# A change to a kernel

A Trainium2 kernel in raw Bass. Each change is traced through the code before it is run; then its result is given, and at the end why.

## The inputs

From the reference program:

~~~python
kernel_name = 'mk_adaln_attn_ffn_d1_seqx_r4_b869f1'
~~~

The reference program's inputs, by name, type and shape:

~~~text
x: float32 [32, 64, 256]
cond_256: float32 [32, 64]
L0_cond_rms_w: float32 [256]
L0_cond_wg_W: float32 [256, 8]
L0_cond_wg_b: float32 [8]
L0_cond_gg_W: float32 [64, 8]
L0_cond_gg_b: float32 [8]
L0_cond_W1: float32 [8, 256, 512]
L0_cond_b1: float32 [8, 512]
L0_cond_W2: float32 [8, 512, 512]
L0_cond_b2: float32 [8, 512]
L0_cond_W3: float32 [8, 512, 256]
L0_cond_b3: float32 [8, 256]
L0_attn_Wq: float32 [256, 1024]
L0_attn_bq: float32 [1024]
L0_attn_Wk: float32 [256, 1024]
L0_attn_bk: float32 [1024]
L0_attn_Wv: float32 [256, 1024]
L0_attn_bv: float32 [1024]
L0_attn_Wo: float32 [1024, 256]
L0_attn_bo: float32 [256]
L0_cond2_Wqkv: float32 [768, 256]
L0_cond2_bqkv: float32 [768]
L0_cond2_Wout: float32 [256, 256]
L0_cond2_bout: float32 [256]
L0_cond2_Wc1: float32 [256, 320]
L0_cond2_bc1: float32 [256]
L0_cond2_Wc2: float32 [16, 256]
L0_cond2_bc2: float32 [16]
L0_cond2_We1: float32 [256, 64]
L0_cond2_be1: float32 [256]
L0_cond2_We2: float32 [256, 256]
L0_cond2_be2: float32 [256]
L0_cond2_ln_g: float32 [256]
L0_cond2_ln_b: float32 [256]
L0_ffn_weight: float32 [256, 256]
L0_ffn_bias: float32 [256]
L0_ffn_delta_w: float32 [256, 8]
L0_ffn_delta_act: float32 [1]
~~~

## The kernel

This version passes the check below. Parts that the changes do not touch are left out, as marked.

~~~python
from contextlib import ExitStack
import numpy as np
import concourse.bass as bass
from concourse import mybir
F32 = mybir.dt.float32
BF16 = mybir.dt.bfloat16
I32 = mybir.dt.int32
ALU = mybir.AluOpType
ACT = mybir.ActivationFunctionType
X = mybir.AxisListType.X
P = 128
BATCH, SEQ, HID, COND = 32, 64, 256, 64
TOK = BATCH * SEQ
TT = TOK // P
KH = HID // P
EXP, MID, TOPK = 8, 512, 2
KM = MID // P
SLOT_TILES = (TOPK * TOK + EXP * (P - 1)) // P
H1, D1 = 16, 64
C1 = H1 * D1 // P
H2, D2 = 16, 16
C2 = H2 * D2 // P
PAIR = 2 * D2
HALF = H1 // 2
GATE_PAD = 32
BLK = 32
NBLK = HID // BLK
LN2 = float(np.log(2.0))
FI = 0.3 * 0.7
RMS_EPS, LN_EPS, MOD_EPS = 1e-6, 1e-5, 1e-8
TINY, FP4_MAX = 1e-30, 6.0
ROUND = 1.5 * 2.0 ** 22
NEG = -3.0e38
EXPONENT = 0x7F800000
COLS = dict(rms=KH, wg=KH * EXP, b1=EXP * KM, b2=EXP * KM, bq=C1, bk=C1, bq2=C2, bk2=2 * C2, wc2=KH * H2, pe=KH * SEQ)
ROWS = dict(bo=HID, bout=HID, bffn=HID, bc2=H2, delta=1)
HALF_ROWS = dict(bv=HALF * D1, bv2=HALF * D2)
SETUP_ROWS = dict(be2=HID, ln_g=HID, ln_b=HID)
AUG = dict(cond=BATCH, gg=EXP, wc1=HID, we1=HID)
AUG_K = COND + 2
def offsets(fields):
    out, at = {}, 0
    for name, width in fields.items():
        out[name] = (at, at + width)
        at += width
    return out, at
def l2_slot(g, odd, r):
    return 8 * (g % 2) + 4 * (g // 2) + 2 * odd + r
def exists(t, n):
    return not isinstance(t, int) or 0 <= t < n
def later(t):
    return not isinstance(t, int) or t > 0
class Steps:
    def __init__(self, engine, sem, base=0):
        self.engine, self.sem, self.base, self.n = engine, sem, base, 0
    def __call__(self, instruction):
        instruction.then_inc(self.sem, 1)
        self.n += 1
        self.engine.wait_ge(self.sem, self.base + self.n)
def build(nc, t_in, out):
    ctx = ExitStack()
    with ctx:
        sb = lambda name, shape, dt=F32: ctx.enter_context(nc.sbuf_tensor(name, shape, dt))
        sem = lambda name: ctx.enter_context(nc.semaphore(name))
        dram = lambda name, shape, dt: nc.dram_tensor(name, shape, dt, kind="Internal").ap()
        expert_out = dram("expert_out", (SLOT_TILES * P, HID), F32)
        arena = sb("arena", [P, EXP * 4096])
        L1_SIZE = KH * H1 * D1
        l1_weights = sb("l1_weights", [P, 4 * L1_SIZE])
        wq, wk, wv, wo = (l1_weights[:, n * L1_SIZE:(n + 1) * L1_SIZE].rearrange("p (k n) -> p k n", k=k)
                          for n, k in enumerate((KH, KH, KH, C1)))
        col_off, col_n = offsets(COLS)
        cols = sb("cols", [P, col_n])
        row_off, row_n = offsets(ROWS)
        rows = sb("rows", [P, row_n])
        half_off, half_n = offsets(HALF_ROWS)
        half_rows = sb("half_rows", [P, half_n])
        aug_off, aug_n = offsets(AUG)
        aug = sb("aug", [AUG_K, aug_n])
        b3 = sb("b3", [P, EXP * HID])
        field_t = sb("field_t", [P, TT, P])
        wffn = sb("wffn", [P, KH, HID])
        ident = sb("ident", [P, P])
        before = sb("before", [P, P], BF16)
        ones = sb("ones", [P, P], BF16)
        causal = sb("causal", [P, SEQ])
        weight_of = sb("weight_of", [P, TOPK, TT])
        slot_of = sb("slot_of", [P, TOPK, TT], I32)
        slot_tok = sb("slot_tok", [P, SLOT_TILES], I32)
        tile_expert = sb("tile_expert", [1, SLOT_TILES], I32)
        act_inv = sb("act_inv", [P, 2])
        maskb = sb("maskb", [P, TT * EXP], BF16)
        xg = sb("xg", [P, HID])
        xg_t = sb("xg_t", [P, KH, P])
        h1 = sb("h1", [P, MID])
        h1_t = sb("h1_t", [P, KM, P])
        h2 = sb("h2", [P, MID])
        h2_t = sb("h2_t", [P, KM, P])
        y = sb("y", [P, HID])
        col = lambda name: cols[:, col_off[name][0]:col_off[name][1]]
        row = lambda name: rows[:, row_off[name][0]:row_off[name][1]]
        half_row = lambda name: half_rows[:, half_off[name][0]:half_off[name][1]]
        part = lambda name, k: aug[0:k, aug_off[name][0]:aug_off[name][1]]
        W1_AT, W2_AT, W3_AT, E_SIZE = 0, KH * MID, KH * MID + KM * MID, 4096
        class Region:
            def __init__(self, buffer, at, end):
                self.buffer, self.at, self.end = buffer, at, end
            def __call__(self, *shape, parts=P):
                n = int(np.prod(shape))
                assert self.at + n <= self.end
                ap = self.buffer[0:parts, self.at:self.at + n]
                self.at += n
                if len(shape) == 2:
                    ap = ap.rearrange("p (a b) -> p a b", b=shape[1])
                if len(shape) == 3:
                    ap = ap.rearrange("p (a b c) -> p a b c", b=shape[1], c=shape[2])
                return ap
        SETUP_FROM = 3
        r = Region(arena, SETUP_FROM * E_SIZE, EXP * E_SIZE)
        x_t = r(KH, TOK)
        sq_t = r(KH, TOK)
# ... lines 122 to 162 left out
        srow = lambda name: setup_rows[0:BATCH, set_off[name][0]:set_off[name][1]]
        r = Region(arena, 0, EXP * E_SIZE)
        wq2, wk2, wv2 = r(KH, HID), r(KH, 2 * HID), r(KH, HID)
        wc1 = r(KH, HID)
# ... lines 167 to 186 left out
        ps = ctx.enter_context(nc.psum_tensor("ps", [P, 8, 512], F32))
# ... lines 188 to 211 left out
        fp_ps = sem("fp_ps")
        fvar_set = sem("fvar_set")
        froot_set = sem("froot_set")
        fp_set = sem("fp_set")
        ft_ps = sem("ft_ps")
        ft_set = sem("ft_set")
        falog_ps = sem("falog_ps")
        falog_set = sem("falog_set")
        faexp_set = sem("faexp_set")
        fa_set = sem("fa_set")
        fat_ps = sem("fat_ps")
        tanh_set = sem("tanh_set")
        pow_set = sem("pow_set")
        wq_set = sem("wq_set")
        wqt_ps = sem("wqt_ps")
        setup_done = sem("setup_done")
        arena_free = sem("arena_free")
        field_set = sem("field_set")
        x_gathered = sem("x_gathered")
        xt_ps = sem("xt_ps")
        xt_set = sem("xt_set")
        l1_ps = sem("l1_ps")
        h1_set = sem("h1_set")
        h1t_ps = sem("h1t_ps")
        h1t_set = sem("h1t_set")
        l2_ps = sem("l2_ps")
        h2_set = sem("h2_set")
        h2t_ps = sem("h2t_ps")
        h2t_set = sem("h2t_set")
        y_ps = sem("y_ps")
        y_set = sem("y_set")
        y_stored = sem("y_stored")
        l2w_loaded = sem("l2w_loaded")
        y_gathered = sem("y_gathered")
        x_tile = sem("x_tile")
        m_set = sem("m_set")
        mt_ps = sem("mt_ps")
# ... lines 249 to 287 left out
        xqt_set = sem("xqt_set")
        f_ps = sem("f_ps")
        fin_set = sem("fin_set")
        stored = sem("stored")
        cols_loaded = sem("cols_loaded")
        aug_loaded = sem("aug_loaded")
        b3_loaded = sem("b3_loaded")
        gatew_set = sem("gatew_set")
        squared = sem("squared")
        gatet_set = sem("gatet_set")
        gatetok_ps = sem("gatetok_ps")
        hot_set = sem("hot_set")
        ids_ps = sem("ids_ps")
        ids_set = sem("ids_set")
        a_set = sem("a_set")
        v2_zeroed = sem("v2_zeroed")
        block = ctx.enter_context(nc.Block())
        SMALL = 5
        SIDE_STEPS = 8
        @block.sync
        def _(sp):
            sp.dma_start(cols[:, :], t_in["cols"]).then_inc(cols_loaded, 16)
            sp.dma_start(x_t, t_in["x_t"].rearrange("(k p) n -> p k n", p=P)).then_inc(xt_loaded, 16)
            sp.dma_start(aug[:, :], t_in["aug"]).then_inc(aug_loaded, 16)
            sp.dma_start(rows[:, :], t_in["rows"].to_broadcast([P, row_n])).then_inc(small_loaded, 16)
            for half in range(2):
                sp.dma_start(half_rows[half * SEQ:(half + 1) * SEQ, :],
                             t_in["half_rows"][half:half + 1, :].to_broadcast([SEQ, half_n])).then_inc(small_loaded, 16)
            sp.dma_start(setup_rows, t_in["setup_rows"].to_broadcast([P, set_n])).then_inc(small_loaded, 16)
            sp.dma_start(we2, t_in["we2_t"].rearrange("(k p) n -> p k n", p=P)).then_inc(small_loaded, 16)
            sp.dma_start(w_raw, t_in["ffn_w"].rearrange("(k p) n -> p k n", p=P)).then_inc(ffn_loaded, 16)
            sp.dma_start(w_delta, t_in["ffn_dw"].rearrange("(k p) n -> p k n", p=P)).then_inc(ffn_loaded, 16)
            def expert(e):
                at = e * E_SIZE
                for name, off, k, n in (("w1", W1_AT, KH, MID), ("w2", W2_AT, KM, MID), ("w3", W3_AT, KM, HID)):
                    sp.dma_start(arena[:, at + off:at + off + k * n].rearrange("p (k n) -> p k n", n=n),
                                 t_in[name][e].rearrange("(k p) n -> p k n", p=P)).then_inc(moe_loaded, 16)
            for e in range(EXP):
                if e == 0:
                    expert(e)
                    sp.dma_start(b3[:, :], t_in["b3"].to_broadcast([P, EXP * HID])).then_inc(b3_loaded, 16)
                    continue
                sp.wait_ge(moe_loaded, 48 * e)
                if e == SETUP_FROM:
                    sp.wait_ge(arena_free, 1)
                expert(e)
            sp.wait_ge(setup_done, 1)
            for dst, name in ((wq, "wq"), (wk, "wk"), (wv, "wv"), (wo, "wo")):
                sp.dma_start(dst[:, :, :], t_in[name].rearrange("(k p) n -> p k n", p=P)).then_inc(w1_loaded, 16)
            sp.wait_ge(y_ps, SLOT_TILES)
            for dst, name in ((wq2, "wq2"), (wk2, "wk2"), (wv2, "wv2"), (wc1, "wc1"), (wout2, "wout2")):
                sp.dma_start(dst, t_in[name].rearrange("(k p) n -> p k n", p=P)).then_inc(l2w_loaded, 16)
            sp.dma_start(x_in, t_in["x"][0:P, :]).then_inc(x_tile, 16)
            with sp.Fori(0, TT - 1) as t:
                sp.wait_ge(x1_set, t + 1)
                sp.dma_start(x_in, t_in["x"][bass.ds((t + 1) * P, P), :]).then_inc(x_tile, 16)
                sp.wait_ge(fin_set, t + 1)
                sp.dma_start(out[bass.ds(t * P, P), :], fin).then_inc(stored, 16)
            sp.wait_ge(fin_set, TT)
            sp.dma_start(out[(TT - 1) * P:TT * P, :], fin).then_inc(stored, 16)
            sp.wait_ge(stored, 16 * (TT + 1))
        @block.gpsimd
        def _(pool):
            pool.memset(ident[:, :], 0.0).then_inc(ident_set, 1)
            pool.memset(causal[:, :], 1.0).then_inc(ident_set, 1)
            pool.memset(before[:, :], 1.0).then_inc(ident_set, 1)
            pool.memset(ones[:, :], 1.0).then_inc(consts_set, 1)
            for table, pattern, cm in ((iota_m8, [[0, TT], [1, EXP]], 0), (tile_start, [[P, SLOT_TILES]], 0),
                                       (iota_lo, [[1, P]], 0), (iota_hi, [[1, SLOT_TILES]], 0),
                                       (iota_row, [[0, TOPK], [1, TT]], 0), (iota_p, [[0, 1]], 1)):
                pool.iota(table, pattern=pattern, base=-EXP if table is iota_m8 else 0, channel_multiplier=cm,
                          allow_small_or_imprecise_dtypes=True).then_inc(consts_set, 1)
            pool.wait_ge(ident_set, 3)
            pool.affine_select(out=ident[:, :], in_=ident[:, :], compare_op=ALU.not_equal, fill=1.0, base=0,
                               pattern=[[-1, P]], channel_multiplier=1).then_inc(consts_set, 1)
            pool.affine_select(out=before[:, :], in_=before[:, :], compare_op=ALU.is_gt, fill=0.0, base=0,
                               pattern=[[1, P]], channel_multiplier=-1).then_inc(consts_set, 1)
            pool.wait_ge(consts_set, 9)
            for half in range(2):
                if half:
                    pool.wait_ge(mask_set, 1)
                part_ = causal[half * SEQ:(half + 1) * SEQ, :]
                pool.affine_select(out=part_, in_=part_, compare_op=ALU.is_ge, fill=0.0, base=0,
                                   pattern=[[-1, SEQ]], channel_multiplier=1).then_inc(mask_set, 1)
            pool.wait_ge(mask_set, 2)
            pool.wait_ge(ids_set, 1)
            for j in range(SLOT_TILES):
                if j:
                    pool.wait_ge(xt_ps, j)
                pool.indirect_dma_start(
                    out=xg[:, :], out_offset=None, in_=t_in["x"],
                    in_offset=bass.IndirectOffsetOnAxis(ap=slot_tok[:, j:j + 1], axis=0)).then_inc(x_gathered, 16)
            pool.wait_ge(y_ps, SLOT_TILES)
            pool.memset(v2, 0.0).then_inc(v2_zeroed, 1)
            pool.memset(fin, 0.0).then_inc(stored, 16)
            pool.wait_ge(y_stored, 16 * SLOT_TILES)
            for t in range(TT):
                if t:
                    pool.wait_ge(m_set, t)
                for c in range(TOPK):
                    pool.indirect_dma_start(
                        out=yg[:, c, :], out_offset=None, in_=expert_out,
                        in_offset=bass.IndirectOffsetOnAxis(ap=slot_of[:, c, t:t + 1], axis=0)).then_inc(y_gathered, 16)
        @block.tensor
        def _(pe):
            mm = pe.matmul
            pe.wait_ge(xt_loaded, 16)
            pe.wait_ge(gatew_set, 3)
            for k in range(KH):
                for g in range(4):
# ... lines 398 to 412 left out
            for b, src in ((2, gate_t), (3, cond_t)):
                for n in range(4):
                    last = pe.transpose(ps[:, b, n * P:(n + 1) * P], src[:, n * P:(n + 1) * P], ident[:, :])
            last.then_inc(gatetok_ps, 1)
            for k in range(KH):
                last = mm(ps[:, 4, k * BATCH:(k + 1) * BATCH], part("we1", COND + 1)[:, k * P:(k + 1) * P],
                          part("cond", COND + 1), start=True, stop=True)
            last.then_inc(fhid_ps, 1)
            pe.wait_ge(masks_set, 1)
            mm(bank(2, TT * EXP), before[:, :], maskb[:, :], start=True, stop=True)
            mm(bank(3, TT * EXP), ones[:, :], maskb[:, :], start=True, stop=True).then_inc(rank_ps, 1)
            pe.wait_ge(hot_set, 1)
            for n in range(TOPK * TT):
                last = mm(bank(0, 2 * SLOT_TILES), lo_hot[:, n, :], hi_ids[:, n, :, :], start=n == 0, stop=n == TOPK * TT - 1)
            last.then_inc(ids_ps, 1)
            pe.wait_ge(small_loaded, 16 * SMALL)
            pe.wait_ge(fhid_set, 1)
            for k in range(KH):
                last = mm(ps[0:BATCH, 7, 0:HID], f_hid[:, k, :], we2[:, k, :], start=k == 0, stop=k == KH - 1)
            last.then_inc(fp_ps, 1)
            pe.wait_ge(experts_set, 1)
            flat = arena[:, :]
            def turn_x(j):
                pe.wait_ge(x_gathered, 16 * (j + 1))
                for k in range(KH):
                    last = pe.transpose(ps[:, 5, k * P:(k + 1) * P], xg[:, k * P:(k + 1) * P], ident[:, :])
                last.then_inc(xt_ps, 1)
            def layer1(j):
                e = pe.value_load(tile_expert[0:1, bass.ds(j, 1)], min_val=0, max_val=EXP - 1)
                pe.wait_ge(moe_loaded, 48 * (e + 1))
                pe.wait_ge(xt_set, j + 1)
                at = e * E_SIZE + W1_AT
                for k in range(KH):
                    last = mm(bank(0), xg_t[:, k, :], flat[:, bass.ds(at + k * MID, MID)], start=k == 0, stop=k == KH - 1)
                last.then_inc(l1_ps, 1)
            def turn(src, b, ready, done, j):
                pe.wait_ge(ready, j + 1)
                for k in range(KM):
                    last = pe.transpose(ps[:, b, k * P:(k + 1) * P], src[:, k * P:(k + 1) * P], ident[:, :])
                last.then_inc(done, 1)
            def layer2(j):
                e = pe.value_load(tile_expert[0:1, bass.ds(j, 1)], min_val=0, max_val=EXP - 1)
                pe.wait_ge(h1t_set, j + 1)
                at = e * E_SIZE + W2_AT
                for k in range(KM):
                    last = mm(bank(2), h1_t[:, k, :], flat[:, bass.ds(at + k * MID, MID)], start=k == 0, stop=k == KM - 1)
                last.then_inc(l2_ps, 1)
            def layer3(j):
                e = pe.value_load(tile_expert[0:1, bass.ds(j, 1)], min_val=0, max_val=EXP - 1)
                pe.wait_ge(h2t_set, j + 1)
                if later(j):
                    pe.wait_ge(y_set, j)
                at = e * E_SIZE + W3_AT
                for k in range(KM):
                    last = mm(bank(4, HID), h2_t[:, k, :], flat[:, bass.ds(at + k * HID, HID)], start=k == 0, stop=k == KM - 1)
                last.then_inc(y_ps, 1)
            def expert_step(j):
                if exists(j, SLOT_TILES):
                    layer2(j)
                if exists(j - 1, SLOT_TILES):
                    layer3(j - 1)
                if exists(j, SLOT_TILES):
                    turn(h2, 3, h2_set, h2t_ps, j)
                if exists(j + 1, SLOT_TILES):
                    turn(h1, 1, h1_set, h1t_ps, j + 1)
                if exists(j + 2, SLOT_TILES):
                    layer1(j + 2)
                if exists(j + 3, SLOT_TILES):
                    turn_x(j + 3)
            def side_stage(j):
                if j == 1:
                    pe.wait_ge(fp_set, 1)
                    for k in range(KH):
                        last = pe.transpose(ps[:, 6, k * BATCH:(k + 1) * BATCH], f_a[:, k * P:(k + 1) * P],
                                            ident[0:BATCH, 0:BATCH])
                    last.then_inc(ft_ps, 1)
                if j == 2:
                    pe.wait_ge(ft_set, 1)
                    pe_tab = col("pe").rearrange("p (k n) -> p k n", k=KH)
                    for k in range(KH):
                        last = mm(ps[0:BATCH, 7, 0:SEQ], f_t[:, k, :], pe_tab[:, k, :], start=k == 0, stop=k == KH - 1)
                    last.then_inc(falog_ps, 1)
                if j in (4, 5):
                    pe.wait_ge(fa_set, 1)
                    if j == 5:
                        pe.wait_ge(field_set, 1)
                    for b in range(2):
                        at = ((j - 4) * 2 + b) * 8
                        last = mm(bank(6 + b), ones_f, field[:, at:at + 8, :], start=True, stop=True)
                    last.then_inc(fat_ps, 1)
                if j == 7:
                    pe.wait_ge(wq_set, 1)
                    pe.wait_ge(field_set, 2)
                    for o in range(KH):
                        for k in range(KH):
                            last = pe.transpose(ps[:, 6, k * HID + o * P:k * HID + (o + 1) * P],
                                                w_q[:, o, k * P:(k + 1) * P], ident[:, :])
                    last.then_inc(wqt_ps, 1)
            pe.wait_ge(ids_set, 1)
            for j in range(-3, SIDE_STEPS):
                expert_step(j)
                side_stage(j)
            with pe.Fori(SIDE_STEPS, SLOT_TILES - 3) as j:
                expert_step(j)
            for j in range(SLOT_TILES - 3, SLOT_TILES + 1):
                expert_step(j)
            pe.wait_ge(w1_loaded, 16 * 4)
            pe.wait_ge(y_set, SLOT_TILES)
            def halves():
                return [(s, slice(s * SEQ, (s + 1) * SEQ)) for s in range(2)]
            def take_wait(b):
                mm(ps[:, b, 0:1], ones[:, :], ones[:, 0:1], start=True, stop=True)
            def l1_turn_m(t):
                pe.wait_ge(m_set, t + 1)
                if later(t):
                    pe.wait_ge(exp1_set, 2 * t)
                for k in range(KH):
                    last = pe.transpose(ps[:, 0, k * P:(k + 1) * P], m_rows[:, k * P:(k + 1) * P], ident[:, :])
                last.then_inc(mt_ps, 1)
            def l1_q_or_k(t, wt):
                for n, b in enumerate((3, 0)):
                    if wt is wk:
                        pe.wait_ge(qk_set, 4 * t + n + 1)
                    elif n == 0:
                        pe.wait_ge(mt_set, t + 1)
                    for c in range(4):
                        f = (n * 4 + c) * P
                        for k in range(KH):
                            last = mm(ps[:, b, c * P:(c + 1) * P], wt[:, k, f:f + P], m_t[:, k, :],
                                      start=k == 0, stop=k == KH - 1)
                    last.then_inc(qk_ps, 1)
            def l1_v(t, s):
                pe.wait_ge(qk_set, 4 * t + 3 + s)
                for k in range(KH):
                    for r in range(2):
                        last = mm(ps[r * SEQ:(r + 1) * SEQ, (3, 0)[s], :], m_t[:, k, s * SEQ:(s + 1) * SEQ],
                                  wv[:, k, r * 512:(r + 1) * 512], start=k == 0, stop=k == KH - 1,
                                  tile_position=(0, r * SEQ))
                last.then_inc(v_ps, 1)
# ... lines 552 to 564 left out
            def turn_p(p, banks, done):
                for m in range(HALF):
                    last = pe.transpose(banks[m // 4][:, m % 4 * P:(m % 4 + 1) * P],
                                        p[:, 2 * m:2 * m + 2, :], ident[:, :])
                    if m % 4 == 3:
                        last.then_inc(done, 1)
            def l1_turn_p(t):
                pe.wait_ge(p1_set, t + 1)
                if later(t):
                    pe.wait_ge(ob_set, t)
                    pe.wait_ge(x1t_set, t)
                turn_p(p1, T1, pt1_ps)
            def l1_context(t):
# ... lines 578 to 580 left out
                for r in range(2):
                    rows_ = slice(r * SEQ, (r + 1) * SEQ)
                    for cm in range(4):
                        for s, q in halves():
                            for g in range(2):
                                at, h = cm * P + s * SEQ, 2 * cm + g
                                last = mm(ps[g * D1:(g + 1) * D1, 1 + r, at:at + SEQ], v[rows_, s, h * D1:(h + 1) * D1],
                                          pt1[rows_, 4 * g + cm, q], start=True, stop=True, tile_position=(r * SEQ, g * D1))
                    last.then_inc(ctx_ps, 1)
            def l1_out(t):
                pe.wait_ge(ctx_set, 2 * t + 2)
                for c in range(C1):
                    last = mm(bank(1, HID), ctx_t[:, c, :], wo[:, c, :], start=c == 0, stop=c == C1 - 1)
                last.then_inc(o_ps, 1)
            def l1_turn_x1(t):
                pe.wait_ge(x1_set, t + 1)
                for k in range(KH):
                    last = pe.transpose(ps[:, 2, k * P:(k + 1) * P], x1[:, k * P:(k + 1) * P], ident[:, :])
                last.then_inc(x1t_ps, 1)
            def l2_qk(t):
                pe.wait_ge(x1t_set, t + 1)
                for b, wt, chunks in ((4, wq2, C2), (5, wk2, 2 * C2)):
                    for c in range(chunks):
                        for k in range(KH):
                            last = mm(ps[:, b, c * P:(c + 1) * P], wt[:, k, c * P:(c + 1) * P], x1_t[:, k, :],
                                      start=k == 0, stop=k == KH - 1)
                    last.then_inc(qk2_ps, 1)
            def l2_hidden(t):
                if later(t):
                    pe.wait_ge(a_set, t)
                for c in range(KH):
                    dst = ps[:, 6, c * P:(c + 1) * P]
                    for k in range(KH):
                        mm(dst, wc1[:, k, c * P:(c + 1) * P], x1_t[:, k, :], start=k == 0, stop=False)
                    last = mm(dst, part("wc1", AUG_K)[:, c * P:(c + 1) * P],
                              part("cond", AUG_K)[:, bass.ds(2 * t, 2)].unsqueeze(2).to_broadcast([AUG_K, 2, SEQ]),
                              start=False, stop=True)
                last.then_inc(hc_ps, 1)
            def l2_coherence_v(t):
                pe.wait_ge(hc_set, t + 1)
                wc2 = col("wc2").rearrange("p (k n) -> p k n", k=KH)
                for k in range(KH):
                    mm(ps[:, 6, HID:HID + H2], hc_t[:, k, :], wc2[:, k, :], start=k == 0, stop=k == KH - 1)
                for s, q in halves():
                    for k in range(KH):
                        for r in range(2):
                            last = mm(ps[r * SEQ:(r + 1) * SEQ, 6, s * P:(s + 1) * P], x1_t[:, k, q],
                                      wv2[:, k, r * P:(r + 1) * P], start=k == 0, stop=k == KH - 1,
                                      tile_position=(0, r * SEQ))
                last.then_inc(v2_ps, 1)
# ... lines 631 to 647 left out
            def l2_turn_p(t):
                pe.wait_ge(p2_set, t + 1)
                pe.wait_ge(v2_set, t + 1)
                if later(t):
                    pe.wait_ge(fin_set, t)
                turn_p(p2, T2, pt2_ps)
            def l2_context(t):
                pe.wait_ge(pt2_set, 2 * t + 2)
                take_wait(4)
                for r in range(2):
                    rows_ = slice(r * SEQ, (r + 1) * SEQ)
                    for s, q in halves():
                        for odd in range(2):
                            for g in range(4):
                                last = mm(ps[g * PAIR:(g + 1) * PAIR, 4 + r, s * SEQ:(s + 1) * SEQ], v2[rows_, s, 2 * g + odd, :],
                                          pt2[rows_, l2_slot(g, odd, r) // 2, q], start=odd == 0, stop=odd == 1,
                                          tile_position=(r * SEQ, g * PAIR))
                last.then_inc(out2_ps, 1)
            def l2_out(t):
                pe.wait_ge(out2_set, t + 1)
                for c in range(C2):
                    last = mm(bank(6, HID), out2_t[:, c, :], wout2[:, c, :], start=c == 0, stop=c == C2 - 1)
                last.then_inc(a_ps, 1)
            def l2_turn_q(t):
                pe.wait_ge(xq_set, t + 1)
                for k in range(KH):
                    last = pe.transpose(ps[:, 7, k * P:(k + 1) * P], xq[:, k * P:(k + 1) * P], ident[:, :])
                last.then_inc(xqt_ps, 1)
            def l2_ffn(t):
                pe.wait_ge(xqt_set, t + 1)
                for k in range(KH):
                    last = mm(bank(7, HID), xq_t[:, k, :], wffn[:, k, :], start=k == 0, stop=k == KH - 1)
                last.then_inc(f_ps, 1)
# ... lines 681 to 723 left out
            token_step(1)
            with pe.Fori(2, TT - 1) as t:
                token_step(t)
            for t in range(TT - 1, TT + 2):
                token_step(t)
        @block.scalar
        def _(act):
# ... lines 731 to 752 left out
            def copy_x(j):
                act.wait_ge(xt_ps, j + 1)
                act.copy(xg_t[:, :, :], ps[:, 5, 0:KH * P].rearrange("p (k q) -> p k q", k=KH)).then_inc(xt_set, 1)
            def relu(dst, b, bias, ready, done, j):
                e = act.value_load(tile_expert[0:1, bass.ds(j, 1)], min_val=0, max_val=EXP - 1)
                act.wait_ge(ready, j + 1)
                at = col_off[bias][0]
                for k in range(KM):
                    last = f(dst[:, k, :], ps[:, b, k * P:(k + 1) * P], ACT.Relu, bias=cols[:, bass.ds(e * KM + at + k, 1)])
                last.then_inc(done, 1)
            def expert_step(j):
                if exists(j, SLOT_TILES):
                    relu(h2_t, 3, "b2", h2t_ps, h2t_set, j)
                if exists(j + 1, SLOT_TILES):
                    relu(h1_t, 1, "b1", h1t_ps, h1t_set, j + 1)
                if exists(j + 3, SLOT_TILES):
                    if exists(j + 2, SLOT_TILES) and (not isinstance(j, int) or j > -3):
                        act.wait_ge(l1_ps, j + 3)
                    copy_x(j + 3)
                if exists(j - 1, SLOT_TILES):
                    act.wait_ge(y_set, j)
                    act.dma_start(expert_out[bass.ds((j - 1) * P, P), :], y[:, :]).then_inc(y_stored, 16)
            def side_stage(j):
                if j == -1:
                    act.wait_ge(fvar_set, 1)
                    f(f_s[:, 3:4], f_s[:, 2:3], ACT.Sqrt).then_inc(froot_set, 1)
                if j == 2:
                    act.wait_ge(falog_set, 1)
                    f(fa, fa, ACT.Exp).then_inc(faexp_set, 1)
            for j in range(-3, SIDE_STEPS):
                expert_step(j)
                side_stage(j)
            with act.Fori(SIDE_STEPS, SLOT_TILES - 3) as j:
                expert_step(j)
            for j in range(SLOT_TILES - 3, SLOT_TILES + 1):
                expert_step(j)
            act.wait_ge(y_ps, SLOT_TILES)
            def l1_m(t):
                act.wait_ge(mt_ps, t + 1)
                act.copy(m_t, ps[:, 0, 0:KH * P].rearrange("p (k q) -> p k q", k=KH)).then_inc(mt_set, 1)
            def l1_q_or_k(t, dst, bias, at):
                for n in range(2):
                    act.wait_ge(qk_ps, 4 * t + at + n + 1)
                    for c in range(4):
                        cc = n * 4 + c
                        last = f(dst[:, cc, :], ps[:, (3, 0)[n], c * P:(c + 1) * P], ACT.Tanh, bias=col(bias)[:, cc:cc + 1])
                    last.then_inc(qk_set, 1)
            def l1_v(t):
                act.wait_ge(vb_set, 2 * t + 2)
                f(v, v, ACT.Tanh).then_inc(v_set, 1)
            def l1_exp(t):
                act.wait_ge(s1_ps, t + 1)
                for n in range(2):
                    f(e1[:, 8 * n:8 * n + 8, :], heads(S1[n]), ACT.Exp, scale=D1 ** -0.5).then_inc(exp1_set, 1)
            def l1_pt(t):
                for n in range(2):
                    act.wait_ge(pt1_ps, 2 * t + n + 1)
                    act.copy(pt1[:, 4 * n:4 * n + 4, :], T1[n].rearrange("p (m q) -> p m q", m=4)).then_inc(pt1_set, 1)
            def l1_tanh_o(t):
                act.wait_ge(ob_set, t + 1)
                f(o_rows, o_rows, ACT.Tanh).then_inc(o_set, 1)
            def l1_x1t(t):
                act.wait_ge(x1t_ps, t + 1)
                act.copy(x1_t, ps[:, 2, 0:KH * P].rearrange("p (k q) -> p k q", k=KH)).then_inc(x1t_set, 1)
            def l2_qk(t):
                for n, (dst, b, bias) in enumerate(((q2_t, 4, "bq2"), (k2_t, 5, "bk2"))):
                    act.wait_ge(qk2_ps, 2 * t + n + 1)
                    for c in range(dst.shape[1]):
                        last = f(dst[:, c, :], ps[:, b, c * P:(c + 1) * P], ACT.Identity, bias=col(bias)[:, c:c + 1])
                    last.then_inc(qk2_set, 1)
            def l2_hc(t):
                act.wait_ge(hc_ps, t + 1)
                f(hc_t, ps[:, 6, 0:KH * P].rearrange("p (k q) -> p k q", k=KH), ACT.Tanh).then_inc(hc_set, 1)
            def l2_ez(t):
                act.wait_ge(z_set, t + 1)
                f(ez, zc, ACT.Exp, scale=-1.0).then_inc(ez_set, 1)
            def l2_exp(t):
                for n in range(2):
                    act.wait_ge(u2_set, 2 * t + n + 1)
                    h = slice(8 * n, 8 * n + 8)
                    f(u2[:, h, :], u2[:, h, :], ACT.Exp, scale=D2 ** -0.5).then_inc(exp2_set, 1)
            def l2_out2(t):
                act.wait_ge(out2_ps, t + 1)
                act.copy(out2_t, ps[:, 4:4 + C2, 0:P]).then_inc(out2_set, 1)
            def l2_xqt(t):
                act.wait_ge(xqt_ps, t + 1)
                act.copy(xq_t, ps[:, 7, 0:KH * P].rearrange("p (k q) -> p k q", k=KH)).then_inc(xqt_set, 1)
# ... lines 840 to 868 left out
            for t in range(-1, 2):
                token_step(t)
            with act.Fori(2, TT - 1) as t:
                token_step(t)
            for t in range(TT - 1, TT + 2):
                token_step(t)
        @block.vector
        def _(dve):
            tt, ts, stt, red = dve.tensor_tensor, dve.tensor_scalar, dve.scalar_tensor_tensor, dve.tensor_reduce
            bc = lambda ap, n: ap.unsqueeze(2).to_broadcast([ap.shape[0], ap.shape[1], n])
            step = Steps(dve, dve_step)
            def quantise(step, x, q, tmp, mag, amax, scale, inv, mult, mult_inv, blocks):
                xb = lambda ap: ap.rearrange("p (b k) -> p b k", k=BLK)
                step(red(amax, xb(x), X, ALU.max, apply_absolute_value=True))
                step(ts(amax, amax, TINY, None, ALU.max))
                step(ts(scale.bitcast(I32), amax.bitcast(I32), EXPONENT, None, ALU.bitwise_and))
                if mult_inv is None:
                    step(stt(scale, scale, 0.25, mult, ALU.mult, ALU.mult))
                else:
# ... lines 888 to 890 left out
                step(ts(tmp, tmp, FP4_MAX, -FP4_MAX, ALU.min, ALU.max))
                step(ts(mag.bitcast(I32), tmp.bitcast(I32), EXPONENT, None, ALU.bitwise_and))
                step(ts(mag, mag, 1.0, ROUND, ALU.max, ALU.mult))
                step(tt(tmp, tmp, mag, ALU.add))
# ... lines 895 to 908 left out
            by_tile = lambda b: ps[:, b, :].rearrange("p (n g e) -> p g n e", n=4, g=4)
            quad = lambda ap: ap.rearrange("p (g n) -> p g n", n=4)
            step(ts(quad(var), by_tile(2)[:, :, :, EXP], 1.0 / HID, RMS_EPS, ALU.mult, ALU.add))
            dve.tensor_copy(newton, var).then_inc(var_set, 1)
# ... lines 913 to 937 left out
            step(red(count, tot[:, :, 0:TT], X, ALU.add))
            step(ts(pad_i, count, float(P - 1), None, ALU.add))
            step(ts(pad_i, pad_i, -P, None, ALU.bitwise_and))
            step(tt(pad_f, pad_i, count, ALU.subtract))
            step(dve.tensor_copy(tot[:, :, TT:TT + 1], pad_f.unsqueeze(2)))
            step(dve.memset(scan_zero, 0.0))
            fl = lambda ap: ap.rearrange("p e i -> p (e i)")
            step(dve.tensor_tensor_scan(fl(incl), fl(tot), fl(scan_zero), 0.0, ALU.add, ALU.add))
            step(tt(excl, incl, tot, ALU.subtract))
# ... lines 947 to 950 left out
            step(dve.tensor_copy(slot_of[:, :, :], slot_f))
            step(ts(slot_lo, slot_of[:, :, :], P - 1, None, ALU.bitwise_and))
            step(ts(slot_hi, slot_of[:, :, :], 7, None, ALU.logical_shift_right))
            flat2 = lambda ap: ap.rearrange("p c i -> p (c i)")
            step(dve.tensor_copy(lo_f, flat2(slot_lo)))
            step(dve.tensor_copy(hi_f, flat2(slot_hi)))
            N = TOPK * TT
            step(tt(hi_hot, bc(hi_f, SLOT_TILES), iota_hi.unsqueeze(1).to_broadcast([P, N, SLOT_TILES]), ALU.is_equal))
            step(ts(hi_ids[:, :, 0, :], hi_hot, iota_p, None, ALU.mult))
            step(tt(hi_ids[:, :, 1, :], hi_hot, bc(flat2(iota_row), SLOT_TILES), ALU.mult))
            tt(lo_hot, bc(lo_f, P), iota_lo.unsqueeze(1).to_broadcast([P, N, P]), ALU.is_equal).then_inc(hot_set, 1)
            step(tt(ends_le[0:1], incl[0:1, :, TT:TT + 1].rearrange("p e o -> p o e").to_broadcast([1, SLOT_TILES, EXP]),
                    bc(tile_start[0:1, :], EXP), ALU.is_le))
            step(red(expert_f[0:1, :], ends_le[0:1], X, ALU.add))
            ts(tile_expert[:, :], expert_f[0:1, :], float(EXP - 1), None, ALU.min).then_inc(experts_set, 1)
            dve.wait_ge(ids_ps, 1)
            step(dve.tensor_copy(ids_f, bank(0, 2 * SLOT_TILES).rearrange("p (h j) -> p h j", h=2)))
            stt(slot_tok[:, :], ids_f[:, 1, :], float(P), ids_f[:, 0, :], ALU.mult, ALU.add).then_inc(ids_set, 1)
            dve.wait_ge(expo_set, 2)
            step(red(gate_sum, expo, X, ALU.add))
# ... lines 971 to 975 left out
            def copy_out(dst, b, ready, done, j):
                dve.wait_ge(ready, j + 1)
                dve.tensor_copy(dst[:, :], bank(b)).then_inc(done, 1)
            def add_b3(j):
                e = dve.value_load(tile_expert[0:1, bass.ds(j, 1)], min_val=0, max_val=EXP - 1)
                dve.wait_ge(y_ps, j + 1)
                if later(j):
                    dve.wait_ge(y_stored, 16 * j)
                tt(y[:, :], bank(4, HID), b3[:, bass.ds(e * HID, HID)], ALU.add).then_inc(y_set, 1)
            def expert_step(j):
                if exists(j, SLOT_TILES):
                    copy_out(h2, 2, l2_ps, h2_set, j)
                if exists(j - 1, SLOT_TILES):
                    add_b3(j - 1)
                if exists(j + 2, SLOT_TILES):
                    copy_out(h1, 0, l1_ps, h1_set, j + 2)
            def side_stage(j):
                if j == -1:
                    dve.wait_ge(small_loaded, 16 * SMALL)
                    dve.wait_ge(fp_ps, 1)
                    step(tt(f_a, ps[0:BATCH, 7, 0:HID], srow("be2"), ALU.add))
                    step(red(f_s[:, 0:1], f_a, X, ALU.add))
                    step(ts(f_s[:, 0:1], f_s[:, 0:1], 1.0 / HID, None, ALU.mult))
                    step(ts(f_a, f_a, f_s[:, 0:1], None, ALU.subtract))
                    step(tt(f_b, f_a, f_a, ALU.mult))
                    step(red(f_s[:, 1:2], f_b, X, ALU.add))
                    ts(f_s[:, 2:3], f_s[:, 1:2], 1.0 / HID, LN_EPS, ALU.mult, ALU.add).then_inc(fvar_set, 1)
                if j == 0:
                    dve.wait_ge(froot_set, 1)
                    dve.wait_ge(fvar_set, 1)
                    step(dve.reciprocal(f_s[:, 3:4], f_s[:, 3:4]))
                    step(tt(f_s[:, 4:5], f_s[:, 2:3], f_s[:, 3:4], ALU.mult))
                    step(tt(f_s[:, 4:5], f_s[:, 4:5], f_s[:, 3:4], ALU.mult))
                    step(ts(f_s[:, 4:5], f_s[:, 4:5], -0.5, 1.5, ALU.mult, ALU.add))
                    step(tt(f_s[:, 3:4], f_s[:, 3:4], f_s[:, 4:5], ALU.mult))
                    step(ts(f_a, f_a, f_s[:, 3:4], None, ALU.mult))
                    step(tt(f_a, f_a, srow("ln_g"), ALU.mult))
                    tt(f_a, f_a, srow("ln_b"), ALU.add).then_inc(fp_set, 1)
                if j == 1:
                    dve.wait_ge(ft_ps, 1)
                    dve.tensor_copy(f_t, ps[:, 6, 0:KH * BATCH].rearrange("p (k b) -> p k b", k=KH)).then_inc(ft_set, 1)
                if j == 2:
                    dve.wait_ge(falog_ps, 1)
                    step(red(fa_max[:, 0:1], ps[0:BATCH, 7, 0:SEQ], X, ALU.max))
                    ts(fa, ps[0:BATCH, 7, 0:SEQ], fa_max[:, 0:1], None, ALU.subtract).then_inc(falog_set, 1)
                if j == 3:
                    dve.wait_ge(faexp_set, 1)
                    step(red(fa_max[:, 1:2], fa, X, ALU.add))
                    step(dve.reciprocal(fa_max[:, 2:3], fa_max[:, 1:2]))
                    step(ts(fa, fa, fa_max[:, 2:3], FI, ALU.mult, ALU.mult))
                    step(dve.memset(ones_f, 1.0))
                    tt(field, fa.unsqueeze(1).to_broadcast([BATCH, BATCH, SEQ]), bc(ident[0:BATCH, 0:BATCH], SEQ), ALU.mult
                       ).then_inc(fa_set, 1)
                if j in (4, 5):
                    dve.wait_ge(fat_ps, j - 3)
                    at = (j - 4) * 2 * 4
                    dve.tensor_copy(field_t[:, at:at + 8, :], ps[:, 6:8, :].rearrange("p b (i q) -> p (b i) q", q=P)
                                    ).then_inc(field_set, 1)
                if j == 6:
                    dve.wait_ge(ffn_loaded, 32)
                    dve.wait_ge(pow_set, 2)
                    step(dve.tensor_copy(w_delta, w_scale))
                    two = lambda ap: ap.rearrange("p k n -> p (k n)")
                    quantise(step, two(w_raw), two(w_q), two(w_tmp), two(w_mag), two(w_amax), two(w_scale), two(w_inv),
                             two(w_delta), None, KH * NBLK).then_inc(wq_set, 1)
                if j == 7:
                    dve.wait_ge(wqt_ps, 1)
                    dve.wait_ge(pow_set, 3)
                    dve.tensor_copy(wffn[:, :, :], ps[:, 6, :].rearrange("p (k o) -> p k o", k=KH)).then_inc(setup_done, 1)
            dve.wait_ge(b3_loaded, 16)
            dve.wait_ge(mask_set, 2)
            for j in range(-2, SIDE_STEPS):
                expert_step(j)
                side_stage(j)
            with dve.Fori(SIDE_STEPS, SLOT_TILES - 3) as j:
                expert_step(j)
            for j in range(SLOT_TILES - 3, SLOT_TILES + 1):
                expert_step(j)
            LOOP_STEPS = 26
            def l1_mix(t, step):
                dve.wait_ge(y_gathered, 16 * TOPK * (t + 1))
                step(ts(m_rows, yg[:, 0, :], weight_of[:, 0, bass.ds(t, 1)], None, ALU.mult))
                stt(m_rows, yg[:, 1, :], weight_of[:, 1, bass.ds(t, 1)], m_rows, ALU.mult, ALU.add).then_inc(m_set, 1)
            def l1_v(t, step):
                for s, b in enumerate((3, 0)):
                    dve.wait_ge(v_ps, 2 * t + s + 1)
                    tt(v[:, s, :], bank(b), half_row("bv"), ALU.add).then_inc(vb_set, 1)
            def l1_softmax(t, step):
                for n in range(2):
                    dve.wait_ge(exp1_set, 2 * t + n + 1)
                    h = slice(8 * n, 8 * n + 8)
                    step(tt(e1[:, h, :], e1[:, h, :], causal[:, :].unsqueeze(1).to_broadcast([P, 8, SEQ]), ALU.mult))
                step(red(z1, e1, X, ALU.add))
                step(dve.reciprocal(r1, z1))
                tt(p1, e1, bc(r1, SEQ), ALU.mult).then_inc(p1_set, 1)
            def l1_ctx(t, step):
                for n in range(2):
                    dve.wait_ge(ctx_ps, 2 * t + n + 1)
                    dve.tensor_copy(ctx_t[:, 4 * n:4 * n + 4, :], ps[:, 1 + n, :].rearrange("p (c q) -> p c q", c=4)
                                    ).then_inc(ctx_set, 1)
            def l1_bias_o(t, step):
                dve.wait_ge(o_ps, t + 1)
                tt(o_rows, bank(1, HID), row("bo"), ALU.add).then_inc(ob_set, 1)
            def l1_residual(t, step):
                dve.wait_ge(o_set, t + 1)
                dve.wait_ge(x_tile, 16 * (t + 1))
                if later(t):
                    dve.wait_ge(x1t_ps, t)
                tt(x1, x_in, o_rows, ALU.add).then_inc(x1_set, 1)
            def l2_z_v(t, step):
                dve.wait_ge(v2_ps, t + 1)
                tt(zc, ps[:, 6, HID:HID + H2], row("bc2"), ALU.add).then_inc(z_set, 1)
                for s in range(2):
                    dst = v2[:, s, :, :].rearrange("p (g o) (w d) -> p g (o w) d", o=2, w=2)[:, :, 0::3, :]
                    src = lambda ap: ap.rearrange("p (g o d) -> p g o d", o=2, d=D2)
                    last = tt(dst, src(ps[:, 6, s * P:(s + 1) * P]), src(half_row("bv2")), ALU.add)
                    if s == 0:
# ... lines 1093 to 1097 left out
            def l2_shift(t, step):
                dve.wait_ge(s2_ps, t + 1)
                for n in range(2):
                    step(red(mx2[:, 8 * n:8 * n + 8], heads(S2[n]), X, ALU.max))
                for n in range(2):
                    h = slice(8 * n, 8 * n + 8)
                    tt(u2[:, h, :], heads(S2[n]), bc(mx2[:, h], SEQ), ALU.subtract).then_inc(u2_set, 1)
            def l2_softmax(t, step):
                dve.wait_ge(ez_set, t + 1)
                step(ts(coh, ez, 1.0, None, ALU.add))
                step(dve.reciprocal(coh, coh))
                dve.wait_ge(exp2_set, 2 * t + 2)
                step(red(z2, u2, X, ALU.add))
                step(stt(r2, coh, MOD_EPS, z2, ALU.add, ALU.mult))
                step(dve.reciprocal(r2, r2))
                step(stt(r2, coh, 1.0 - FI, r2, ALU.mult, ALU.mult))
                tt(p2, u2, bc(r2, SEQ), ALU.mult).then_inc(p2_set, 1)
            def l2_field(t, step):
                share = field_t[:, bass.ds(t, 1), :].to_broadcast([P, 4, P])
                for n in range(2):
                    dve.wait_ge(pt2_ps, 2 * t + n + 1)
                    tt(pt2[:, 4 * n:4 * n + 4, :], T2[n].rearrange("p (m q) -> p m q", m=4), share, ALU.add
                       ).then_inc(pt2_set, 1)
            def l2_quantise(t, step):
                dve.wait_ge(a_ps, t + 1)
                tt(a_rows, bank(6, HID), row("bout"), ALU.add).then_inc(a_set, 1)
                dve.wait_ge(a_set, t + 1)
                quantise(step, a_rows, xq, q_tmp, q_mag, q_amax, q_scale, q_inv, act_inv[:, 0:1], act_inv[:, 1:2], NBLK
                         ).then_inc(xq_set, 1)
            def l2_result(t, step):
                dve.wait_ge(f_ps, t + 1)
                dve.wait_ge(stored, 16 * (t + 1))
                tt(fin, bank(7, HID), x1_bias, ALU.add).then_inc(fin_set, 1)
# ... lines 1131 to 1156 left out
            token_step(1, step)
            with dve.Fori(2, TT - 1) as t:
                inner = Steps(dve, dve_step, step.n + LOOP_STEPS * (t - 2))
                token_step(t, inner)
# ... lines 1161 to 1164 left out
def kernel(x, cond_256, L0_cond_rms_w, L0_cond_wg_W, L0_cond_wg_b, L0_cond_gg_W, L0_cond_gg_b, L0_cond_W1, L0_cond_b1,
# ... lines 1166 to 1168 left out
           L0_cond2_ln_g, L0_cond2_ln_b, L0_ffn_weight, L0_ffn_bias, L0_ffn_delta_w, L0_ffn_delta_act):
    import concourse.bacc as bacc
    from concourse.bass_utils import run_bass_kernel_spmd
    a = np.asarray
# ... lines 1173 to 1179 left out
    inv = np.float32(10000.0) ** np.repeat(np.arange(0, HID, 2, dtype=np.float32) / np.float32(HID), 2)
    pe = np.sin(pos[:, None] / inv[None, :]).astype(np.float32)
    wqkv = a(L0_cond2_Wqkv).reshape(3, HID, HID)
    bqkv = a(L0_cond2_bqkv).reshape(3, HID)
    def split_pairs(m):
        heads = a(m).reshape(-1, H2 // 2, 2, D2)
        parts = [np.zeros_like(heads), np.zeros_like(heads)]
        for odd in range(2):
            parts[odd][:, :, odd] = heads[:, :, odd]
        return np.concatenate([v.reshape(-1, HID) for v in parts], axis=1)
    cols = dict(
        rms=chunks(L0_cond_rms_w, KH), wg=krows(L0_cond_wg_W, KH),
# ... lines 1192 to 1202 left out
    aug = dict(
        cond=np.concatenate([a(cond_256).T, one, one]),
        gg=np.concatenate([a(L0_cond_gg_W), a(L0_cond_wg_b)[None], a(L0_cond_gg_b)[None]]),
        wc1=np.pad(np.concatenate([wc1[:, HID:].T, a(L0_cond2_bc1)[None]]), ((0, 1), (0, 0))),
        we1=np.pad(np.concatenate([a(L0_cond2_We1).T, a(L0_cond2_be1)[None]]), ((0, 1), (0, 0))))
# ... lines 1208 to 1219 left out
    t_in = {name: nc.dram_tensor(f"in_{name}", v.shape, mybir.dt.from_np(v.dtype), kind="ExternalInput").ap()
            for name, v in arrays.items()}
    out = nc.dram_tensor("out", (TOK, HID), F32, kind="ExternalOutput").ap()
# ... lines 1223 to 1226 left out
~~~

## The check

Each version is built for the chip and then run in the instruction-level simulator with its race detector on. The run must end, and the outputs must be finite and agree with the reference within bounds. A version can fail by a data race, a semaphore race, a deadlock, NaN or inf, wrong values, a read of memory that it has not written, or a refusal by the build. The simulator fills memory that was never written with NaN and refuses most reads of bytes that still belong to an earlier tile. The race detector takes semaphore waits and drains, with what follows from them, as order. Queue order serves between TensorE's matmuls and transposes, except in the row-tile case below; on another engine it does not order a compute instruction's write after an earlier compute instruction's read, whatever the distance. It also counts as data races, when nothing orders them, two engines on one PSUM bank and 32-partition quadrant, reads included; two matmuls from different row tiles of one tiling mode into one bank and quadrant; and two Pool instructions in which different Q7 cores both read or both write the same 16 partitions, the cores being counted from each operand's start partition. A wait on an engine's compute instruction covers its earlier compute instructions. Most reads of SBUF or PSUM bytes last written under another tensor's name are refused, padding included.

## Change 1, to the kernel above

~~~diff
--- before.py
+++ after.py
@@ -28,6 +28,7 @@
 LN2 = float(np.log(2.0))
 FI = 0.3 * 0.7
 RMS_EPS, LN_EPS, MOD_EPS = 1e-6, 1e-5, 1e-8
+XG = 4
 TINY, FP4_MAX = 1e-30, 6.0
 ROUND = 1.5 * 2.0 ** 22
 NEG = -3.0e38
@@ -90,7 +91,7 @@
         tile_expert = sb("tile_expert", [1, SLOT_TILES], I32)
         act_inv = sb("act_inv", [P, 2])
         maskb = sb("maskb", [P, TT * EXP], BF16)
-        xg = sb("xg", [P, HID])
+        xg = [sb(f"xg{n}", [P, HID]) for n in range(XG)]
         xg_t = sb("xg_t", [P, KH, P])
         h1 = sb("h1", [P, MID])
         h1_t = sb("h1_t", [P, KM, P])
@@ -372,10 +373,10 @@
             pool.wait_ge(mask_set, 2)
             pool.wait_ge(ids_set, 1)
             for j in range(SLOT_TILES):
-                if j:
-                    pool.wait_ge(xt_ps, j)
+                if j >= XG:
+                    pool.wait_ge(xt_ps, j - XG + 1)
                 pool.indirect_dma_start(
-                    out=xg[:, :], out_offset=None, in_=t_in["x"],
+                    out=xg[j % XG][:, :], out_offset=None, in_=t_in["x"],
                     in_offset=bass.IndirectOffsetOnAxis(ap=slot_tok[:, j:j + 1], axis=0)).then_inc(x_gathered, 16)
             pool.wait_ge(y_ps, SLOT_TILES)
             pool.memset(v2, 0.0).then_inc(v2_zeroed, 1)
@@ -435,13 +436,13 @@
             def turn_x(j):
                 pe.wait_ge(x_gathered, 16 * (j + 1))
                 for k in range(KH):
-                    last = pe.transpose(ps[:, 5, k * P:(k + 1) * P], xg[:, k * P:(k + 1) * P], ident[:, :])
+                    last = pe.transpose(ps[:, 5, k * P:(k + 1) * P], xg[j % XG][:, k * P:(k + 1) * P], ident[:, :])
                 last.then_inc(xt_ps, 1)
             def layer1(j):
                 e = pe.value_load(tile_expert[0:1, bass.ds(j, 1)], min_val=0, max_val=EXP - 1)
+                at = pe.snap(e * E_SIZE + W1_AT)
                 pe.wait_ge(moe_loaded, 48 * (e + 1))
                 pe.wait_ge(xt_set, j + 1)
-                at = e * E_SIZE + W1_AT
                 for k in range(KH):
                     last = mm(bank(0), xg_t[:, k, :], flat[:, bass.ds(at + k * MID, MID)], start=k == 0, stop=k == KH - 1)
                 last.then_inc(l1_ps, 1)
@@ -452,17 +453,17 @@
                 last.then_inc(done, 1)
             def layer2(j):
                 e = pe.value_load(tile_expert[0:1, bass.ds(j, 1)], min_val=0, max_val=EXP - 1)
+                at = pe.snap(e * E_SIZE + W2_AT)
                 pe.wait_ge(h1t_set, j + 1)
-                at = e * E_SIZE + W2_AT
                 for k in range(KM):
                     last = mm(bank(2), h1_t[:, k, :], flat[:, bass.ds(at + k * MID, MID)], start=k == 0, stop=k == KM - 1)
                 last.then_inc(l2_ps, 1)
             def layer3(j):
                 e = pe.value_load(tile_expert[0:1, bass.ds(j, 1)], min_val=0, max_val=EXP - 1)
+                at = pe.snap(e * E_SIZE + W3_AT)
                 pe.wait_ge(h2t_set, j + 1)
                 if later(j):
                     pe.wait_ge(y_set, j)
-                at = e * E_SIZE + W3_AT
                 for k in range(KM):
                     last = mm(bank(4, HID), h2_t[:, k, :], flat[:, bass.ds(at + k * HID, HID)], start=k == 0, stop=k == KM - 1)
                 last.then_inc(y_ps, 1)
@@ -509,13 +510,9 @@
                                                 w_q[:, o, k * P:(k + 1) * P], ident[:, :])
                     last.then_inc(wqt_ps, 1)
             pe.wait_ge(ids_set, 1)
-            for j in range(-3, SIDE_STEPS):
+            for j in range(-3, SLOT_TILES + 1):
                 expert_step(j)
                 side_stage(j)
-            with pe.Fori(SIDE_STEPS, SLOT_TILES - 3) as j:
-                expert_step(j)
-            for j in range(SLOT_TILES - 3, SLOT_TILES + 1):
-                expert_step(j)
             pe.wait_ge(w1_loaded, 16 * 4)
             pe.wait_ge(y_set, SLOT_TILES)
             def halves():
@@ -779,13 +776,9 @@
                 if j == 2:
                     act.wait_ge(falog_set, 1)
                     f(fa, fa, ACT.Exp).then_inc(faexp_set, 1)
-            for j in range(-3, SIDE_STEPS):
+            for j in range(-3, SLOT_TILES + 1):
                 expert_step(j)
                 side_stage(j)
-            with act.Fori(SIDE_STEPS, SLOT_TILES - 3) as j:
-                expert_step(j)
-            for j in range(SLOT_TILES - 3, SLOT_TILES + 1):
-                expert_step(j)
             act.wait_ge(y_ps, SLOT_TILES)
             def l1_m(t):
                 act.wait_ge(mt_ps, t + 1)
@@ -1044,13 +1037,9 @@
                     dve.tensor_copy(wffn[:, :, :], ps[:, 6, :].rearrange("p (k o) -> p k o", k=KH)).then_inc(setup_done, 1)
             dve.wait_ge(b3_loaded, 16)
             dve.wait_ge(mask_set, 2)
-            for j in range(-2, SIDE_STEPS):
+            for j in range(-2, SLOT_TILES + 1):
                 expert_step(j)
                 side_stage(j)
-            with dve.Fori(SIDE_STEPS, SLOT_TILES - 3) as j:
-                expert_step(j)
-            for j in range(SLOT_TILES - 3, SLOT_TILES + 1):
-                expert_step(j)
             LOOP_STEPS = 26
             def l1_mix(t, step):
                 dve.wait_ge(y_gathered, 16 * TOPK * (t + 1))
~~~

### Trace

1. The hunks, in order.
   - Hunk 1 adds the constant `XG = 4`.
   - Hunk 2 turns the SBUF tensor `xg` into four tensors `xg0..xg3`, each [128, 256] F32.
   - Hunk 3 (Pool) waits on `xt_ps` only from `j >= XG`, at `j - XG + 1`. The gather goes to `xg[j % XG]`, and the semaphore is still `x_gathered`.
   - Hunk 4 (`turn_x`) reads `xg[j % XG]` into PSUM bank 5. `layer1` takes `at` through `pe.snap` ahead of its waits.
   - Hunk 5 does the same snap in `layer2` and `layer3`.
   - Hunks 6, 7 and 8 replace the `Fori` loops on PE, Activation and DVE with one Python loop up to `SLOT_TILES + 1`, with `side_stage(j)` on every trip.

2. Space. SLOT_TILES = (4096 + 1016) // 128 = 39.
   - Per partition the printed `sb` tensors come to: arena 131072, l1_weights 32768, cols 1056, rows 3140, half_rows 2560, aug 2208, b3 8192, field_t 8192, wffn 2048, ident through causal 1280, the small tables 832, and the xg to y group 11264.
   - The sum is 204612 bytes before the change. Three more `xg` tensors add 3072, giving 207684.
   - The Trainium skill gives about 208 KiB usable, so about 5,100 bytes remain. Any tensor in the left-out lines is not counted. On the printed lines it fits.

3. Loop ranges.
   - Old PE trips: -3..7, then Fori 8..35, then 36..39. New: -3..39, the same set. Activation is the same, and DVE runs -2..39 both ways.
   - `side_stage(j)` acts only for j in -1..7, so trips 8..39 add nothing.
   - `exists` and `later` now receive ints. At j = 39, `exists(39, 39)` is false and only `layer3(38)`, the store of tile 38 and `add_b3(38)` run, as before.
   - In these loops `step.n` is changed only by the side stages, which run once each, so the base `step.n + LOOP_STEPS * (t - 2)` is undisturbed.
   - `xg[j % XG]` needs a Python int, and `turn_x(j + 3)` now always gets one.

4. The snaps. `e` is loaded from `tile_expert` after `pe.wait_ge(experts_set, 1)`, so taking `at` earlier reads only a value already ordered. At e = 7, `W3_AT` = 1024 + 2048 = 3072, so `at` = 31744. With k = 3 and HID = 256 the slice ends at 31744 + 768 + 256 = 32768, exactly the arena's width. The weight bytes are still read after `moe_loaded`. No order is lost.

5. Buffer reuse. Could gather j overwrite a buffer still being transposed?
   - Gather 4 writes `xg[0]` after `pool.wait_ge(xt_ps, 1)`, the increment on the last transpose of tile 0, which is the last reader of `xg[0]`.
   - Gather 20 writes `xg[0]` after `xt_ps >= 17`, which is tile 16's transpose.
   - Gather 38 writes `xg[2]` after `xt_ps >= 35`, which is tile 34's.
   - The same wait also follows the earlier gather's landing, provided PE's wait really meant that gather. Write-after-read is closed by `j - XG + 1`, but the proviso needs its own test.

6. Does PE's wait mean the right gather?
   - The lines are Pool's `.then_inc(x_gathered, 16)` and PE's `pe.wait_ge(x_gathered, 16 * (j + 1))`.
   - Before the change, gather 1 was issued only after `xt_ps >= 1`. That came after PE had passed `x_gathered >= 16`, so only one gather was ever in flight. The value 16 could come from gather 0 alone, and 32 from gathers 0 and 1 alone.
   - After the change, j = 0, 1, 2, 3 have no wait between them. After `ids_set`, Pool issues four gathers, into xg0, xg1, xg2 and xg3, all raising one semaphore.
   - The Trainium skill's DMA page says that on SWDGE all 16 engines post +1 each as their own share lands. It adds that with two DMAs in flight on one semaphore, a wait for 16·(k+1) can pass before DMA k has landed, and it calls for one semaphore per in-flight slot.
   - An example: engine 15 is slow on gather 0 while engine 0 has finished gathers 0 and 1. Then 15 + 1 = 16, and `turn_x(0)` starts with engine 15's share of `xg0` unwritten.

7. Does anything else order them?
   - Being on one Pool queue does not make all 16 increments of one gather land before the first of the next. The same page states that nothing orders DMAs across the 16 engines and that completion semaphores are the available order.
   - In steady state, gather 20 is issued at `xt_ps >= 17`. At that point PE has passed 16·17 = 272, while gathers 17, 18 and 19 may still be in flight. `turn_x(17)` waits for 288, which increments of 17, 18, 19 and 20 can all reach. The fault therefore recurs on nearly every trip.
   - Only the tail is safe: tile 38's wait of 624 needs every increment.

8. Does the rest of the kernel use one semaphore for several DMAs in flight?
   - `small_loaded` is awaited at its full total, 16·5. `w1_loaded` is awaited at 64 and `ffn_loaded` at 32, again totals.
   - `moe_loaded` has `sp.wait_ge(moe_loaded, 48 * e)` before each next expert, so no partial value is awaited across two experts.
   - `y_gathered` is awaited at 32·(t + 1), and Pool waits for `m_set` t before the next pair.
   - None of these waits at a partial count with later increments free to come, so the new `x_gathered` use is the odd one out.

9. Other possible failures.
   - Deadlock: PE at trip -3 needs gather 0, which Pool issues without any wait on PE past `ids_set`. Gather 4 needs `xt_ps` 1, given at trip -3. No cycle appears.
   - Bank 5: `turn_x(j + 3)` follows `layer1(j + 2)`, which waits on `xt_set` j + 3. That covers the copy of tile j + 2 out of bank 5, so the bank is free.
   - `xg_t` is still guarded by Activation's `l1_ps` wait.

10. Weighing. The first defect met is at `turn_x(0)`, where `wait_ge(x_gathered, 16)` can be met by increments of gathers 0 to 3. The ambiguity lies in the wait itself and exists on every schedule, since Pool issues all four without a wait. On a chip the stale or unwritten read of `xg0` follows from it and depends on timing. The forecast is a semaphore race on `x_gathered`.

Verdict before the run: it fails with a semaphore race (chance of passing: 6 in 100).

### Result

The version failed with a semaphore race.

~~~text
SemaphoreRace: PE (I-507) waits for semaphore $137 x_gathered >= 16, which can be met by Pool (I-160) (incremented it to 16) and also by Pool (I-169) (incremented it to 64): on hardware the wait may pass after either.
~~~

## Trying a fix

Step 6 found this fault. PE (I-507) is the wait of `turn_x(0)` for 16; Pool (I-160) and (I-169) are gathers that reach 16 and 64 on the one `x_gathered`. Each of the `XG` buffers needs its own semaphore, counted in rounds.

~~~diff
--- before.py
+++ after.py
@@ -229,5 +229,5 @@
         arena_free = sem("arena_free")
         field_set = sem("field_set")
-        x_gathered = sem("x_gathered")
+        x_gathered = [sem(f"x_gathered{n}") for n in range(XG)]
         xt_ps = sem("xt_ps")
         xt_set = sem("xt_set")
@@ -378,5 +378,5 @@
                 pool.indirect_dma_start(
                     out=xg[j % XG][:, :], out_offset=None, in_=t_in["x"],
-                    in_offset=bass.IndirectOffsetOnAxis(ap=slot_tok[:, j:j + 1], axis=0)).then_inc(x_gathered, 16)
+                    in_offset=bass.IndirectOffsetOnAxis(ap=slot_tok[:, j:j + 1], axis=0)).then_inc(x_gathered[j % XG], 16)
             pool.wait_ge(y_ps, SLOT_TILES)
             pool.memset(v2, 0.0).then_inc(v2_zeroed, 1)
@@ -435,5 +435,5 @@
             flat = arena[:, :]
             def turn_x(j):
-                pe.wait_ge(x_gathered, 16 * (j + 1))
+                pe.wait_ge(x_gathered[j % XG], 16 * (j // XG + 1))
                 for k in range(KH):
                     last = pe.transpose(ps[:, 5, k * P:(k + 1) * P], xg[j % XG][:, k * P:(k + 1) * P], ident[:, :])
~~~

Gather j raises semaphore j % 4, and the next gather on it waits for `xt_ps` at j + 1, after PE passed 16 * (j // 4 + 1). So each wait has one source. Slots 0 to 2 end at 160 and slot 3 at 144. The build already took the four buffers. Three more semaphores must fit, and a left-out use of `x_gathered` would break the build; both look unlikely. A race hidden behind the first is the remaining risk. Chance of passing: 91 in 100.

The patched version passed the check.

The patched version passed, so the run confirms that one semaphore per buffer, counted in rounds, clears the race, that the three added semaphores fit and that no left-out line broke the build; it was not run on a chip. The patch cures the fault: it adds no wait, and the four buffers, snaps and unrolled loops stay. No run tested those parts alone. Ordering each gather after PE's wait for the one before, as the passing kernel did, would also remove the race, but would leave only one gather in flight.

## Why change 1 failed

The deciding rule comes from the Trainium skill's DMA page: the engines each post +1 as their own share lands, so with two transfers in flight on one semaphore a partial count names neither. In the passing kernel `pool.wait_ge(xt_ps, j)` held each gather until PE had passed its wait for the one before.

A chip could read stale data too: that page reports stale partitions on trn2 in one test program with such sharing. This kernel on a chip: not run.

The trace in hindsight. Steps 6 and 7 decided it and hold: the first names the very wait of the message, and the second adds the later case, 288 at tile 17 with gathers up to 20 in flight, of which the message shows nothing.

Step 2 left any unprinted tensors uncounted; the patched version keeps the four `xg` buffers and builds, so that doubt is settled. It also keeps the snaps, the unrolled loops and the `xt_ps` reuse guard, and its pass bears out steps 3 to 5 and the deadlock answer of step 9 for the check. The proviso at the end of step 5 was the right one to leave open: the reuse guard is sound only once PE's wait means one particular gather.

To carry over. When a DMA target grows from one buffer to several and the issuer's wait is loosened to match, check whether a wait at a partial count can now be met by later transfers on the same semaphore. Where it can, give each in-flight slot its own semaphore, or order the later transfer after the wait or after the increments that the wait counts. A wait for the full total of a group on one semaphore is safe if no further increment is free to come.
